# A change to a kernel

A Trainium2 kernel in raw Bass. Each change is traced through the code before it is run; then its result is given, and at the end why.

## The inputs

From the reference program:

~~~python
kernel_name = 'mk_rec_standalone_d1_rec_r8_043d27'
~~~

The reference program's inputs, by name, type and shape:

~~~text
r_numerical_input: float32 [2048, 13]
r_categorical_input: int32 [2048, 26]
L0_rec_emb_tables: float32 [26, 6250, 90]
L0_rec_cross_alphas: float32 [3, 2353]
L0_rec_cross_bias: float32 [3, 2353]
L0_rec_w1: float32 [1024, 2353]
L0_rec_b1: float32 [1024]
L0_rec_g1: float32 [1024]
L0_rec_be1: float32 [1024]
L0_rec_w2: float32 [512, 1024]
L0_rec_b2: float32 [512]
L0_rec_g2: float32 [512]
L0_rec_be2: float32 [512]
L0_rec_w3: float32 [256, 512]
L0_rec_b3: float32 [256]
L0_rec_bn_g: float32 [2609]
L0_rec_bn_b: float32 [2609]
L0_rec_wf: float32 [1, 2609]
L0_rec_bf: float32 [1]
~~~

## The kernel

This version passes the check below. Parts that the changes do not touch are left out, as marked.

~~~python
def wide_cross_mlp(nc, cat, num, table, vec, const, w1t, w2t, w3t, w3n, out):
    from contextlib import ExitStack
    import concourse.bass as bass
    from concourse import mybir
    f32, f16, bf16, i32 = mybir.dt.float32, mybir.dt.float16, mybir.dt.bfloat16, mybir.dt.int32
    ALU = mybir.AluOpType
    ACT = mybir.ActivationFunctionType
    AX = mybir.AxisListType
    PT = 128
    NT, V, E = table.shape
    B, NUM = num.shape
    D = NT * E + NUM
    TILES = B // PT
    C = 2 * PT
    CHUNKS = B // C
    KT = -(-D // PT)
    DP = KT * PT
    LAST = D - (KT - 1) * PT
    TWIN = PT // 2
    assert LAST <= TWIN
    L1, L2, L3 = w1t.shape[2], w2t.shape[2], w3t.shape[2]
    M1, M2, M3 = L1 // PT, L2 // PT, L3 // PT
    NB = 512
    N2 = B // NB
    TB = NB // PT
    GK = NB // PT
    GROUPS = -(-KT // GK)
    YK = NB // C
    YBLOCKS = -(-KT // YK)
    SLOTS = 6
    SHIFT = 4
    BN = 6
    EPS = 1e-05
    ROOM = 14
    TINY = 2.0 ** -100
    BIAS = 127 << 22
    EXPONENT = 0x7F800000
    SEEN1 = TILES // 2
    SEEN2 = N2 // 2
    HELD = 6
    READS = TILES - HELD
    BACK = HELD - 2
    assert M1 * PT == 2 * NB and TB * M1 * PT <= 2 * DP
    table_rows = table.rearrange("a b c -> (a b) c")
    x_spill = nc.dram_tensor("x_spill", (READS * PT, D), f32).ap()
    xt_spill = nc.dram_tensor("xt_spill", (BACK, PT, 2 * KT * PT), f16).ap()
    ay_spill = nc.dram_tensor("ay_spill", (KT, PT), f32).ap()
    h_spill = nc.dram_tensor("h_spill", (TILES, PT, 2 * M1 * PT), f16).ap()
    ctx = ExitStack()
    with ctx:
        def sb(name, shape, dt=f32):
            return ctx.enter_context(nc.sbuf_tensor(name, shape, dt))
        def pb(name, shape):
            return ctx.enter_context(nc.psum_tensor(name, shape, f32))
        def sem(name):
            return ctx.enter_context(nc.semaphore(name))
        W1_WORDS = KT * L1
        HW = M1 * PT
        STAGE = 4 * HW
        arena = sb("arena", [PT, W1_WORDS + STAGE])
        assert SHIFT * L1 <= STAGE
        def words(lo, n):
            return arena[:, lo:lo + n]
        w1 = words(0, W1_WORDS).bitcast(f16).rearrange("p (k s m) -> p k s m", k=KT, s=2)
# ... lines 65 to 70 left out
        nat = sb("nat", [PT, SLOTS, DP])
# ... lines 72 to 75 left out
        w2 = nat[:, 4:6, :].rearrange("p s f -> p (s f)")[:, 0:M1 * L2].bitcast(f16).rearrange(
            "p (k s m) -> p k s m", k=M1, s=2)
        assert M1 * L2 <= 2 * DP
        raw_f, wrap_f = (nat[:, SLOTS - 1, j * TILES * NT:(j + 1) * TILES * NT].rearrange(
            "p (t f) -> p t f", t=TILES) for j in range(2))
        raw = raw_f.bitcast(i32)
        ixf = nat[:, SLOTS - 1, 2 * TILES * NT:3 * TILES * NT].rearrange("p (t f) -> p t f", t=TILES)
        HBLOCK = TB * HW
        h1_place = [nat[:, 0:2, :].rearrange("p s f -> p (s f)")[:, 0:HBLOCK],
                    *(words(j * HBLOCK, HBLOCK) for j in range(N2 - 1))]
        h1b = [place.bitcast(f16).rearrange("p (t s k r) -> p t s k r", t=TB, s=2, k=M1) for place in h1_place]
        AT = (N2 - 1) * HBLOCK
        H2W = M2 * NB
        h2f = [words(AT + q * H2W, H2W).rearrange("p (m r) -> p m r", m=M2) for q in range(2)]
        AT += 2 * H2W
        w3_raw = words(AT + H2W, M2 * L3).rearrange("p (k m) -> p k m", k=M2)
        assert AT + H2W + M2 * L3 <= W1_WORDS and 2 * H2W <= STAGE and N2 == 4
        h2_place = [words(AT, H2W), words(W1_WORDS, H2W), words(W1_WORDS + H2W, H2W), words(HBLOCK, H2W)]
        h2p = [place.bitcast(f16).rearrange("p (s m r) -> p s m r", s=2, m=M2) for place in h2_place]
        w3 = squares_sb[:, 0:M2 * L3].bitcast(f16).rearrange("p (k s m) -> p k s m", k=M2, s=2)
        WN = M3 * L2
        w3o = words(2 * HBLOCK, WN)
        w3o_rest = words(2 * HBLOCK + WN, WN)
        w3o_p = [words(2 * HBLOCK + 2 * WN + i * WN // 2, WN // 2).bitcast(bf16).rearrange("p (m k) -> p m k", m=M3)
                 for i in range(3)]
        assert 4 * WN <= HBLOCK
        a_row = nat[:, 0, :]
        read_slots = [w2_raw[:, :, :].rearrange("p k m -> p (k m)")[:, 0:D], nat[:, 1, 0:D], words(0, D)]
        held = [*(nat[:, 2 + i, :].bitcast(f16).rearrange("p (s k r) -> p s k r", s=2, k=KT) for i in range(BACK)), *xT]
        vec_sb = sb("vec_sb", [PT, vec.shape[1]])
        const_sb = sb("const_sb", [PT, const.shape[1]])
        ident = const_sb[:, 0:PT]
        table_base = const_sb[:, PT:PT + NT]
        ones = sb("ones", [PT, PT])
        index = sb("index", [PT, TILES, NT], i32)
        part1 = sb("part1", [PT, 4])
# ... lines 112 to 152 left out
        shift3_tmp = spread[:, 1, 1, 0:L3]
# ... lines 154 to 158 left out
        mu2p = sb("mu2p", [PT, M2, 2], f16)
# ... lines 160 to 171 left out
        xa = sb("xa", [PT, TILES])
# ... lines 173 to 177 left out
        def take(n):
            at[0] += n
            return vec_sb[:, at[0] - n:at[0]]
# ... lines 181 to 190 left out
        side = pb("side", [PT, NB])
# ... lines 192 to 195 left out
        SH3, FIN_END, SH2, XA, AYT = 16, 20, 32, 52, PT
# ... lines 197 to 229 left out
        s_corr2, s_bias2 = sem("s_corr2"), sem("s_bias2")
        s_acc2 = sem("s_acc2")
        s_h2, s_h2h, s_h2st = sem("s_h2"), sem("s_h2h"), sem("s_h2st")
        s_h2l = sem("s_h2l")
        s_ay, s_ayt, s_ayrow, s_ayout, s_arow = sem("s_ay"), sem("s_ayt"), sem("s_ayrow"), sem("s_ayout"), sem("s_arow")
        s_fin1, s_fin1_ps, s_finc = sem("s_fin1"), sem("s_fin1_ps"), sem("s_finc")
        s_yask, s_ysum, s_ayp = sem("s_yask"), sem("s_ysum"), sem("s_ayp")
        s_w3e = sem("s_w3e")
        s_3ask, s_3sum, s_w3s = sem("s_3ask"), sem("s_3sum"), sem("s_w3s")
        s_fold2, s_w3h, s_w3l = sem("s_fold2"), sem("s_w3h"), sem("s_w3l")
        s_corr3 = sem("s_corr3")
        s_w3o, s_w3o_part, s_w3o_rest = sem("s_w3o"), [sem(f"s_w3o_part{i}") for i in range(3)], sem("s_w3o_rest")
        s_acc3, s_h3 = sem("s_acc3"), sem("s_h3")
        s_xin = [sem(f"s_xin{s}") for s in range(3)]
        s_xa = sem("s_xa")
        s_held = sem("s_held")
        s_fin_in, s_fin_out, s_a3, s_hd = sem("s_fin_in"), sem("s_fin_out"), sem("s_a3"), sem("s_hd")
        s_u, s_up = sem("s_u"), sem("s_up")
        s_z, s_zT, s_zo, s_out = sem("s_z"), sem("s_zT"), sem("s_zo"), sem("s_out")
        block = ctx.enter_context(nc.Block())
        STEPS = KT * M1
        SUM_H_AT, DOTS_AT, SPREAD_AT, SUM_W2_AT, SUM_2_AT = 18, 19, 95, 60, 40
        Y_EVEN, Y_ODD, Y_OWN = {34: 2, 56: 3, 72: 4, 98: 5, 122: 6}, {34: 7, 56: 8, 72: 9}, {132: 0, 143: 1}
        SHIFT2_AT = 110
        TURN_AT, TURN_OWN = {112: 0, 114: 1, 145: 2, 148: 3}, {2: 4}
        SUM_X_AT = 127
        EARLY = M1 - 3
        FIN_AT = 12
        def width(g):
            return min(GK, KT - GK * g)
        def place(t):
            return (t // 2) % 2, t % 2
        def turned(t):
            return YBLOCKS * (t // 2 + 1)
        start_banks = [*tp, *yb, side]
        def tp_bank(t, g):
            return start_banks[g] if t == 0 else tp[(t + g) % 2]
        def acc_bank(t, m):
            if t == 0:
                return acc[m // TB][:, (m % TB) * PT:(m % TB + 1) * PT]
            return acc[m % 2][:, 0:PT]
        def landed(t):
            return 16 * NT * (t // SLOTS + 1)
        @block.sync
        def _(sp):
# ... lines 275 to 281 left out
            def numerical(t):
                s = t % SLOTS
                sp.dma_start(nat[:, s, NT * E:D], num[t * PT:(t + 1) * PT, :]).then_inc(s_num[s], 16)
            def spill(t):
                s = t % SLOTS
                sp.wait_ge(s_gath[s], landed(t))
                sp.wait_ge(s_num[s], 16 * (t // SLOTS + 1))
                sp.dma_start(x_spill[t * PT:(t + 1) * PT, :], nat[:, s, 0:D]).then_inc(s_spill[s], 16)
            def turned_out(t):
                sp.wait_ge(s_lo, GROUPS * (t + 1))
                sp.dma_start(xt_spill[t - READS, :, :], xT_sb[:, (t % 2) * DP:(t % 2 + 1) * DP].bitcast(f16)).then_inc(s_xtout[t % 2], 16)
            def turned_in(i):
                sp.dma_start(nat[:, 2 + i, :].bitcast(f16), xt_spill[i, :, :]).then_inc(s_xtin[i], 16)
            def h_out(t):
                sp.wait_ge(s_hlo, 2 * (t + 1))
                sp.dma_start(h_spill[t, :, :], hp[t % 2].rearrange("p s m r -> p (s m r)")).then_inc(s_hout[t % 2], 16)
            def h_in(j):
                for q in range(2):
                    sp.wait_ge(s_hout[q], 16 * (TB // 2) * (j + 1))
                sp.dma_start(h1b[j].rearrange("p t s k r -> p t (s k r)"),
                             h_spill[TB * j:TB * (j + 1), :, :].rearrange("t p n -> p t n")).then_inc(s_h1in[j], 16)
            def x_in(i):
                sp.dma_start(read_slots[i % 3], x_spill[i * PT:(i + 1) * PT, :]).then_inc(s_xin[i % 3], 16)
            sp.wait_ge(s_pad, 1)
            for t in range(SLOTS):
                numerical(t)
            for t in range(TILES):
                if t < READS:
                    spill(t)
                u = t + 2
                if SLOTS <= u < TILES:
                    sp.wait_ge(s_yfill, turned(u - SLOTS))
                    numerical(u)
                if READS <= t < READS + BACK:
                    turned_out(t)
                if t:
# ... lines 318 to 327 left out
            x_in(0)
            sp.wait_ge(s_acc2, M2)
            x_in(1)
            sp.wait_ge(s_yfill, turned(TILES - 1))
            for i in range(2):
                sp.wait_ge(s_xtout[i % 2], 16 * (BACK // 2))
                turned_in(i)
            sp.wait_ge(s_ayrow, 1)
            sp.dma_start(ay_spill, ayT).then_inc(s_ayout, 16)
            sp.wait_ge(s_ayout, 16)
            sp.dma_start(a_row, ay_spill.rearrange("k p -> (k p)").unsqueeze(0).broadcast_to([PT, DP])).then_inc(s_arow, 16)
            sp.wait_ge(s_acc2, M2 * 2)
            x_in(2)
            for i in range(3, READS):
                sp.wait_ge(s_xa, i - 2)
                x_in(i)
            sp.wait_ge(s_acc2, M2 * N2)
            sp.dma_start(w3o, w3n.rearrange("p m k -> p (m k)")).then_inc(s_w3o, 16)
            for i in range(2, BACK):
                turned_in(i)
            sp.wait_ge(s_zo, 1)
            sp.dma_start(out.rearrange("(t p) o -> t (p o)", p=PT), zT).then_inc(s_out, 16)
            sp.wait_ge(s_out, 16)
        @block.gpsimd
        def _(pool):
            nc.gpsimd.memset(nat[:, :, NT * E:DP], 0.0).then_inc(s_pad, 1)
            pool.wait_ge(s_index, 1)
            for t in range(TILES):
                s = t % SLOTS
                if t == 1:
                    pool.wait_ge(s_index, 2)
                if t >= SLOTS:
                    pool.wait_ge(s_yfill, turned(t - SLOTS))
                for f in range(NT):
                    nc.gpsimd.indirect_dma_start(
                        nat[:, s, f * E:(f + 1) * E], None, table_rows,
                        bass.IndirectOffsetOnAxis(ap=index[:, t, f:f + 1], axis=0),
                    ).then_inc(s_gath[s], 16)
            for j in range(N2):
                for m in range(M2):
                    pool.wait_ge(s_h2h, M2 * j + m + 1)
                    nc.gpsimd.tensor_tensor(h2p[j][:, 1, m, :], h2f[j % 2][:, m, :], h2p[j][:, 0, m, :],
                                            ALU.subtract).then_inc(s_h2l, 1)
            flat = [part.rearrange("p m k -> p (m k)") for part in w3o_p]
            pool.wait_ge(s_w3o_part[0], 1)
            nc.gpsimd.tensor_tensor(w3o_rest, w3o, flat[0], ALU.subtract).then_inc(s_w3o_rest, 1)
            pool.wait_ge(s_w3o_part[1], 1)
            nc.gpsimd.tensor_tensor(flat[2], w3o_rest, flat[1], ALU.subtract).then_inc(s_w3o_part[2], 1)
        @block.scalar
        def _(act):
            def sum_squares(t):
                s = t % SLOTS
                act.wait_ge(s_gath[s], landed(t))
                act.wait_ge(s_num[s], 16 * (t // SLOTS + 1))
                twin = (KT - 1) * PT + TWIN
                nc.scalar.copy(nat[:, s, twin:twin + LAST], nat[:, s, D - LAST:D])
                nc.scalar.activation(squares[:, :], nat[:, s, 0:D], ACT.Square,
                                     accum_out=mx_x[:, t % 2:t % 2 + 1]).then_inc(s_askx, 1)
            def upper(t, g):
                p, j = place(t)
                if g == 0:
                    act.wait_ge(s_scale, t + 1)
                    if t >= 2:
                        act.wait_ge(s_acc, M1 * (t - 1))
                        if t - 2 >= READS:
                            act.wait_ge(s_xtout[t % 2], 16 * ((t - READS) // 2))
                act.wait_ge(s_tp, GROUPS * t + g + 1)
                n = width(g)
                nc.scalar.activation(xT[j][:, 0, GK * g:GK * g + n, :],
                                     tp_bank(t, g)[:, 0:n * PT].rearrange("p (k r) -> p k r", k=n),
                                     ACT.Copy, scale=sc_x[:, p, j:j + 1]).then_inc(s_hi, 1)
            def relu_h1(t, some):
                p, j = place(t)
                for m in some:
                    act.wait_ge(s_acc, M1 * t + m + 1 if t else TB * (m // TB + 1))
                    if m == 0 and t >= 2:
                        act.wait_ge(s_hlo, 2 * (t - 1))
                    nc.scalar.activation(hf[t % 2][:, m, :], acc_bank(t, m), ACT.Relu,
                                         bias=b1[:, m:m + 1], scale=iv_h[:, p, j:j + 1]).then_inc(s_h1, 1)
            def sum_squares_h(t):
                act.wait_ge(s_h1, M1 * (t + 1))
                nc.scalar.activation(squares[:, 0:HW], hf[t % 2].rearrange("p m r -> p (m r)"), ACT.Square,
                                     accum_out=mx_h[:, t % 2:t % 2 + 1]).then_inc(s_askh, 1)
            def upper_h(t):
                act.wait_ge(s_hscale, t + 1)
                if t >= 2:
                    act.wait_ge(s_hout[t % 2], 16 * (t // 2))
                nc.scalar.activation(hp[t % 2][:, 0, :, :], hf[t % 2], ACT.Copy,
                                     scale=sc_h[:, t:t + 1]).then_inc(s_hhi, 1)
            def park_h(t):
                act.wait_ge(s_lo, GROUPS * (t + 2))
                act.wait_ge(s_hhi, t + 1)
                for q in range(2):
                    nc.scalar.copy(tp[q][:, :].rearrange("p (m r) -> p m r", m=TB),
                                   hp[t % 2][:, 0, TB * q:TB * (q + 1), :]).then_inc(s_park, 1)
            def times_p(t):
                s = t % SLOTS
                act.wait_ge(s_rownum, t // 2 + 1)
                act.wait_ge(s_tp, GROUPS * (t + 1))
                if t < READS:
                    act.wait_ge(s_spill[s], 16 * (t // SLOTS + 1))
                nc.scalar.activation(nat[:, s, 0:D], nat[:, s, 0:D], ACT.Copy,
                                     scale=pqt[:, 0, t % 2:t % 2 + 1]).then_inc(s_times, 1)
            def spread_rows(c):
                act.wait_ge(s_bcast, c + 1)
                nc.scalar.copy(spread[:, c % 2, :, :], yb[0][:, :].rearrange("p (i r) -> p i r", i=2)).then_inc(s_spread, 1)
            def root(n, var, scale=1.0):
                act.wait_ge(s_var, n)
                nc.scalar.activation(bn_tmp[:, 1, 0:var.shape[1]], var, ACT.Sqrt, bias=eps[:, 0:1],
                                     scale=scale).then_inc(s_root, 1)
            def upper_w1(k):
                if k >= SHIFT:
                    act.wait_ge(s_w1l, k - SHIFT + 1)
                nc.scalar.activation(w1[:, k, 0, :], w1_raw[:, k, :], ACT.Copy,
                                     scale=sc_w1[:, 0:1]).then_inc(s_w1h, 1)
# ... lines 443 to 490 left out
            def upper_w2(k):
                act.wait_ge(s_fold1, 1 if k < EARLY else 2)
                if k == 0:
                    act.wait_ge(s_yfill, turned(TILES - 5))
                nc.scalar.activation(w2[:, k, 0, :], w2_raw[:, k, :], ACT.Copy, scale=s2[:, k:k + 1]).then_inc(s_w2h, 1)
            t = TILES - 1
            relu_h1(t, [5])
# ... lines 498 to 509 left out
            def relu_h2(j, m):
                act.wait_ge(s_acc2, M2 * j + m + 1)
                if j >= 2:
                    act.wait_ge(s_h2l, M2 * (j - 2) + m + 1)
                    act.wait_ge(s_h2st, M2 * (j - 2) + m + 1)
                for q in range(TB):
                    r = slice(q * PT, (q + 1) * PT)
                    last = nc.scalar.activation(h2f[j % 2][:, m, r], ring2[(M2 * j + m) % len(ring2)][:, r], ACT.Relu,
                                                bias=bias2[:, m:m + 1], scale=iv2[:, TB * j + q:TB * j + q + 1])
                last.then_inc(s_h2, 1)
            def upper_h2(j, m):
                if m == 0 and j == 1:
                    act.wait_ge(s_hlo, 2 * TILES)
                    for q in range(2):
                        act.wait_ge(s_hout[q], 16 * (TILES // 2))
                if m == 0 and j == N2 - 1:
                    act.wait_ge(s_acc2, M2 * 3)
                act.wait_ge(s_h2, M2 * j + m + 1)
                nc.scalar.copy(h2p[j][:, 0, m, :], h2f[j % 2][:, m, :]).then_inc(s_h2h, 1)
            def upper_w3(k):
                act.wait_ge(s_fold2, max(k, 1))
                nc.scalar.activation(w3[:, k, 0, :], w3_raw[:, k, :], ACT.Copy, scale=s3[:, k:k + 1]).then_inc(s_w3h, 1)
            act.wait_ge(s_bias2, 1)
            for j in range(N2 - 1):
                for m in range(M2):
                    relu_h2(j, m)
                    upper_h2(j, m)
                    if j == 1 and m == 1:
                        root(4, mvy[:, :, 1])
                    if j == 1 and m == 2:
                        act.wait_ge(s_ayt, 1)
                        nc.scalar.copy(ayT, side[0:KT, AYT:AYT + PT]).then_inc(s_ayrow, 1)
                    if j == 2 and m == 0:
                        root(5, mv2[:, :, 1], sq_h2[:, 0:1])
            j = N2 - 1
            relu_h2(j, 0)
            upper_h2(j, 0)
# ... lines 547 to 555 left out
            relu_h2(j, 3)
            root(8, mv2[:, 3:4, 1], sq_h2[:, 0:1])
            upper_w3(3)
            upper_h2(j, 3)
            act.wait_ge(s_w3o, 16)
            nc.scalar.copy(w3o_p[0].rearrange("p m k -> p (m k)"), w3o).then_inc(s_w3o_part[0], 1)
            act.wait_ge(s_w3o_rest, 1)
            nc.scalar.copy(w3o_p[1].rearrange("p m k -> p (m k)"), w3o_rest).then_inc(s_w3o_part[1], 1)
            root(9, mv3[:, :, 1], sq_w3[:, 0:1])
            nc.scalar.activation(warm[:, :], ones[:, 0:1], ACT.Sigmoid)
            act.wait_ge(s_zT, 1)
            nc.scalar.activation(zT, side[0:TILES, 0:PT], ACT.Sigmoid).then_inc(s_zo, 1)
        @block.vector
        def _(dve):
            v = nc.vector
            done = [0]
            def link(ins):
                done[0] += 1
                ins.then_inc(s_dve, 1)
                dve.wait_ge(s_dve, done[0])
            def largest(out, in_, axis=AX.X):
                return v.tensor_reduce(out, in_, axis, ALU.max, apply_absolute_value=True)
            def scale_of(col, squared=False):
                link(v.tensor_scalar(bound[:, :], col, TINY, None, ALU.max))
                bits = bound[:, :].bitcast(i32)
                if squared:
                    link(v.tensor_scalar(power[:, :], bits, EXPONENT, 1, ALU.bitwise_and, ALU.logical_shift_right))
                    link(v.tensor_scalar(power[:, :], power[:, :], float(BIAS), None, ALU.add))
                    bits = power[:, :]
                link(v.tensor_scalar(power[:, :], bits, EXPONENT, None, ALU.bitwise_and))
                link(v.reciprocal(rpower[:, :], power[:, :].bitcast(f32)))
            def weight_scale(col, sc, iv):
                scale_of(col)
                link(v.tensor_scalar(sc[:, :], rpower[:, :], 2.0 ** ROOM, None, ALU.mult))
                link(v.tensor_scalar(iv[:, :], power[:, :].bitcast(f32), 2.0 ** -ROOM, None, ALU.mult))
# ... lines 591 to 600 left out
            v.memset(eps[:, :], EPS)
            v.memset(ones[:, :], 1.0).then_inc(s_ones, 1)
            link(v.tensor_tensor(cc_tmp[:, 0, :], b0, alpha[:, :, 1], ALU.mult))
            link(v.tensor_tensor(cc_tmp[:, 1, :], b0, alpha[:, :, 2], ALU.mult))
# ... lines 605 to 622 left out
            def tile_scale(t):
                p, j = place(t)
                dve.wait_ge(s_sumx, t + 1)
                scale_of(tiny[:, SUM_X:SUM_X + 1], squared=True)
                v.tensor_scalar(sc_x[:, p, j:j + 1], rpower[:, :], 2.0 ** ROOM, None, ALU.mult)
                v.tensor_scalar(iv_x[:, t:t + 1], power[:, :].bitcast(f32), 2.0 ** -ROOM, None, ALU.mult)
                v.tensor_scalar(iv_h[:, p, j:j + 1], power[:, :].bitcast(f32), 2.0 ** -ROOM, iv_w1[:, 0:1],
                                ALU.mult, ALU.mult)
                link(v.tensor_scalar(iv_d[:, p, j:j + 1], power[:, :].bitcast(f32), 2.0 ** -ROOM, iv_al[:, 0:1],
                                     ALU.mult, ALU.mult))
                dve.sem_inc(s_scale, 1)
            def lower(t, g):
                p, j = place(t)
                dve.wait_ge(s_hi, GROUPS * t + g + 1)
                n = width(g)
                part = [xT[j][:, q, GK * g:GK * g + n, :] for q in range(2)]
                v.scalar_tensor_tensor(out=part[1], in0=tp_bank(t, g)[:, 0:n * PT].rearrange("p (k r) -> p k r", k=n),
                                       scalar=sc_x[:, p, j:j + 1], in1=part[0],
                                       op0=ALU.mult, op1=ALU.subtract).then_inc(s_lo, 1)
            def lower_w1(k):
                dve.wait_ge(s_w1h, k + 1)
                q, part = (slice(TWIN, PT), 0) if k == KT - 1 else (slice(0, PT), 1)
                v.scalar_tensor_tensor(out=w1[q, k, part, :], in0=w1_raw[q, k, :], scalar=sc_w1[q, 0:1],
                                       in1=w1[q, k, 0, :], op0=ALU.mult, op1=ALU.subtract).then_inc(s_w1l, 1)
            def hidden_scale(t):
                dve.wait_ge(s_sumh, t + 1)
                scale_of(tiny[:, SUM_H:SUM_H + 1], squared=True)
                v.tensor_scalar(sc_h[:, t:t + 1], rpower[:, :], 2.0 ** ROOM, None, ALU.mult)
                link(v.tensor_scalar(iv_hp[:, t:t + 1], power[:, :].bitcast(f32), 2.0 ** -ROOM, None, ALU.mult))
                dve.sem_inc(s_hscale, 1)
            def lower_h(t):
                if t < TILES - 2:
                    for q in range(2):
                        m = slice(TB * q, TB * (q + 1))
                        dve.wait_ge(s_park, 2 * t + q + 1)
                        v.scalar_tensor_tensor(out=hp[t % 2][:, 1, m, :], in0=hf[t % 2][:, m, :], scalar=sc_h[:, t:t + 1],
                                               in1=tp[q][:, :].rearrange("p (m r) -> p m r", m=TB),
                                               op0=ALU.mult, op1=ALU.subtract).then_inc(s_hlo, 1)
                else:
                    dve.wait_ge(s_hhi, t + 1)
                    v.scalar_tensor_tensor(out=hp[t % 2][:, 1, :, :], in0=hf[t % 2], scalar=sc_h[:, t:t + 1],
                                           in1=hp[t % 2][:, 0, :, :], op0=ALU.mult, op1=ALU.subtract).then_inc(s_hlo, 2)
            def h1_statistics(t, some):
                for m in some:
                    dve.wait_ge(s_h1, M1 * t + m + 1)
                    last = v.bn_stats(h1_stats[:, m, t * BN:(t + 1) * BN], hf[t % 2][:, m, :])
                return last
# ... lines 670 to 719 left out
                def write(out):
                    return v.scalar_tensor_tensor(out=out, in0=t[3], scalar=1.5, in1=t[4], op0=ALU.add, op1=ALU.mult)
                return write
            def aggregate(mv, stats, k):
                for j in range(k):
                    last = v.bn_aggr(mv[:, j, :], stats[:, j, :])
                return last
# ... lines 727 to 748 left out
            def second_bounds():
                dve.wait_ge(s_shift2, 1)
                link(v.tensor_tensor(shift2[:, :], side[:, SH2:SH2 + M2], b2, ALU.add))
                link(largest(part2[:, 1:2], shift2[:, :]))
                link(v.scalar_tensor_tensor(out=part2[:, 0:1], in0=part2[:, 0:1], scalar=float(B) ** 0.5,
                                            in1=part2[:, 1:2], op0=ALU.mult, op1=ALU.add))
                dve.sem_inc(s_shift2r, 1)
                dve.sem_inc(s_2ask, 1)
            def second_scale():
                dve.wait_ge(s_2sum, 1)
                weight_scale(tiny[:, SUM_2:SUM_2 + 1], sc_h2, iv_h2)
                link(v.tensor_tensor(sq_h2[:, :], iv_h2[:, :], iv_h2[:, :], ALU.mult))
                dve.sem_inc(s_h2s, 1)
# ... lines 762 to 764 left out
            def ask_w2():
                last = aggregate(mv1, h1_stats[:, :, 0:SEEN1 * BN], M1)
                link(over_root(1, last, mv1[:, :, 1], gw1[:, :])(mu1[:, :]))
                link(largest(mx_2[:, :], mu1[:, :]))
                v.tensor_scalar(mx_2[:, :], mx_2[:, :], (TILES / SEEN1) ** 0.5, None, ALU.mult).then_inc(s_w2ask, 1)
            def scale_w2():
                dve.wait_ge(s_w2sum, 1)
                weight_scale(tiny[:, SUM_W:SUM_W + 1], sc_w2, iv_w2)
                link(v.tensor_scalar(g1, g1, sc_w2[:, 0:1], None, ALU.mult))
                dve.sem_inc(s_w2s, 1)
# ... lines 775 to 809 left out
            def fold1(n, some):
                q = slice(some[0], some[-1] + 1)
                last = aggregate(mv1[:, q, :], h1_stats[:, q, :], len(some))
                over_root(n, last, mv1[:, q, 1], g1[:, q])(s2[:, q]).then_inc(s_fold1, 1)
                dve.wait_ge(s_fold1, n - 1)
            def lower_w2(some):
                for k in some:
                    dve.wait_ge(s_w2h, k + 1)
                    v.scalar_tensor_tensor(out=w2[:, k, 1, :], in0=w2_raw[:, k, :], scalar=s2[:, k:k + 1],
                                           in1=w2[:, k, 0, :], op0=ALU.mult, op1=ALU.subtract).then_inc(s_w2l, 1)
            def means1():
                link(v.tensor_scalar(mu1[:, :], mv1[:, :, 0], sc_mu[:, 0:1], None, ALU.mult))
                link(v.tensor_copy(mu1p[:, :, 0], mu1[:, :]))
                link(v.tensor_tensor(mu1p[:, :, 1], mu1[:, :], mu1p[:, :, 0], ALU.subtract))
            def scales2():
                link(v.reduce_max(iv_mu[:, :], iv_hp[:, :], axis=AX.X))
                link(v.reciprocal(sc_mu[:, :], iv_mu[:, :]))
                link(v.tensor_scalar(iv_corr[:, :], iv_mu[:, :], iv_w2[:, 0:1], -1.0, ALU.mult, ALU.mult))
                link(v.tensor_scalar(iv2[:, :], iv_hp[:, :], iv_w2[:, 0:1], sc_h2[:, 0:1], ALU.mult, ALU.mult))
            def bias_2():
                dve.wait_ge(s_corr2, 1)
                link(v.tensor_copy(corr2[:, :, :], side[:, 0:2 * M2].rearrange("p (m i) -> p m i", i=2)))
                link(v.tensor_tensor(corr2[:, :, 0], corr2[:, :, 0], corr2[:, :, 1], ALU.add))
                link(v.scalar_tensor_tensor(out=bias2[:, :], in0=corr2[:, :, 0], scalar=iv_corr[:, 0:1],
                                            in1=shift2[:, :], op0=ALU.mult, op1=ALU.add))
                link(v.tensor_scalar(bias2[:, :], bias2[:, :], sc_h2[:, 0:1], None, ALU.mult))
                dve.sem_inc(s_bias2, 1)
            def fold_block(g):
                dve.wait_ge(s_yfree, YBLOCKS * (CHUNKS - 1) + g + 1)
                return aggregate(mvy[:, YK * g:, :], y_stats[:, YK * g:, :], min(YK, KT - YK * g))
            def fold_y(last):
                over_root(4, last, mvy[:, :, 1], gy)(ay[:, :]).then_inc(s_ay, 1)
                dve.wait_ge(s_ay, 1)
                largest(mx_y[:, :], ay[:, :]).then_inc(s_yask, 1)
            def cross_constants():
                link(v.tensor_tensor(fin_tmp[:, 0, :], b0, ay[:, :], ALU.mult))
                link(v.tensor_tensor(fin_tmp[:, 1, :], b1x, ay[:, :], ALU.mult))
                link(v.tensor_tensor(fin_tmp[:, 3, :], mvy[:, :, 0], b2x, ALU.add))
                link(v.tensor_tensor(fin_tmp[:, 3, :], b2x, fin_tmp[:, 3, :], ALU.subtract))
                link(v.tensor_tensor(fin_tmp[:, 3, :], fin_tmp[:, 3, :], ay[:, :], ALU.mult))
                link(v.tensor_tensor(fin_tmp[:, 2, :], by, wy, ALU.mult))
                link(v.tensor_tensor(fin_tmp[:, 2, :], fin_tmp[:, 2, :], fin_tmp[:, 3, :], ALU.add))
                v.reduce_sum(fin_sum[:, 0:3], fin_tmp[:, 0:3, :], axis=AX.X).then_inc(s_fin1, 1)
# ... lines 853 to 865 left out
            def third_shift():
                link(v.tensor_scalar(shift3_tmp, w3_raw[:, 0, :], e2[:, 0:1], None, ALU.mult))
                for k in range(1, M2):
                    link(v.scalar_tensor_tensor(out=shift3_tmp, in0=w3_raw[:, k, :], scalar=e2[:, k:k + 1], in1=shift3_tmp,
                                                op0=ALU.mult, op1=ALU.add))
                dve.sem_inc(s_w3e, 1)
            reads = iter(range(READS))
            def read_out(n):
                for _ in range(n):
                    i = next(reads)
                    x = read_slots[i % 3]
                    dve.wait_ge(s_xin[i % 3], 16 * (i // 3 + 1))
                    v.tensor_tensor_reduce(out=x, in0=x, in1=a_row[:, 0:D],
                                           scale=1.0, scalar=0.0, op0=ALU.mult, op1=ALU.add,
                                           accum_out=xa[:, i:i + 1]).then_inc(s_xa, 1)
            def h2_statistics(j, some):
                for m in some:
                    dve.wait_ge(s_h2, M2 * j + m + 1)
                    last = v.bn_stats(h2_stats[:, m, j * BN:(j + 1) * BN], h2f[j % 2][:, m, :])
                    last.then_inc(s_h2st, 1)
            def ask_w3():
                dve.wait_ge(s_w3, 16)
                link(largest(gw2[:, :], w3_raw[:, :, :]))
                link(v.tensor_tensor(gw2[:, :], gw2[:, :], g2, ALU.mult))
                dve.wait_ge(s_h2st, M2 * SEEN2)
                last = aggregate(mv2, h2_stats[:, :, 0:SEEN2 * BN], M2)
                link(over_root(5, last, mv2[:, :, 1], gw2[:, :], sq_h2[:, 0:1])(gw2[:, :]))
                link(largest(mx_3[:, :], gw2[:, :]))
                v.tensor_scalar(mx_3[:, :], mx_3[:, :], (N2 / SEEN2) ** 0.5, None, ALU.mult).then_inc(s_3ask, 1)
            def scale_w3():
                dve.wait_ge(s_3sum, 1)
                weight_scale(tiny[:, SUM_3:SUM_3 + 1], sc_w3, iv_w3)
                link(v.tensor_tensor(iv_w3[:, :], iv_w3[:, :], iv_h2[:, :], ALU.mult))
                dve.sem_inc(s_w3s, 1)
                v.tensor_tensor(sq_w3[:, :], iv_w3[:, :], iv_w3[:, :], ALU.mult)
                link(v.tensor_scalar(g2, g2, sc_w3[:, 0:1], None, ALU.mult))
            def fold2(n, some):
                q = slice(some[0], some[-1] + 1)
                dve.wait_ge(s_h2st, M2 * (N2 - 1) + some[-1] + 1)
                last = aggregate(mv2[:, q, :], h2_stats[:, q, :], len(some))
                over_root(n, last, mv2[:, q, 1], g2[:, q], sq_h2[:, 0:1])(s3[:, q]).then_inc(s_fold2, 1)
                dve.wait_ge(s_fold2, n - 5)
                link(v.tensor_copy(mu2p[:, q, 0], mv2[:, q, 0]))
                v.tensor_tensor(mu2p[:, q, 1], mv2[:, q, 0], mu2p[:, q, 0], ALU.subtract)
            def lower_w3(some):
                for k in some:
                    dve.wait_ge(s_w3h, k + 1)
                    v.scalar_tensor_tensor(out=w3[:, k, 1, :], in0=w3_raw[:, k, :], scalar=s3[:, k:k + 1],
                                           in1=w3[:, k, 0, :], op0=ALU.mult, op1=ALU.subtract).then_inc(s_w3l, 1)
            def h3_statistics(q):
                j, m = divmod(q, M3)
                dve.wait_ge(s_acc3, q + 1)
                ins = v.bn_stats(h3_stats[:, m, j * BN:(j + 1) * BN], ring3[q % len(ring3)][:, :])
                ins.then_inc(s_h3, 1)
# ... lines 920 to 951 left out
            held_weights()
            dve.wait_ge(s_arow, 16)
            read_out(1)
            h2_statistics(1, [3])
# ... lines 956 to 973 left out
            for q in range(M3 * N2):
                h3_statistics(q)
                if q == len(ring3) - 1:
                    read_out(1)
            dve.wait_ge(s_h3, M3 * N2)
            last = aggregate(mv3, h3_stats, M3)
            write = over_root(9, last, mv3[:, :, 1], g3, sq_w3[:, 0:1])
            write(a3p[:, :, 0])
# ... lines 982 to 987 left out
            v.tensor_tensor(u_p[:, :, 0], u_sum[:, :], us3[:, :], ALU.mult)
            link(v.tensor_tensor(u[:, :], u_sum[:, :], us3[:, :], ALU.mult))
            v.tensor_tensor(u_p[:, :, 1], u[:, :], u_p[:, :, 0], ALU.subtract)
            link(v.tensor_tensor(u_rest[:, :], u[:, :], u_p[:, :, 0], ALU.subtract))
            v.tensor_tensor(u_p[:, :, 2], u_rest[:, :], u_p[:, :, 1], ALU.subtract).then_inc(s_up, 1)
            dve.wait_ge(s_held, 1)
            v.tensor_copy(xh[:, :, :], side[:, XA:XA + 2 * HELD].rearrange("p (t i) -> p t i", i=2))
            dve.wait_ge(s_corr3, 1)
            v.tensor_tensor(shift3[:, :], side[:, SH3:SH3 + M3], b3, ALU.add)
            link(v.tensor_copy(corr3[:, :, :], side[:, 0:2 * M3].rearrange("p (m i) -> p m i", i=2)))
            link(v.tensor_tensor(corr3[:, :, 0], corr3[:, :, 0], corr3[:, :, 1], ALU.add))
            link(v.tensor_scalar(corr3[:, :, 0], corr3[:, :, 0], iv_w3[:, 0:1], None, ALU.mult))
            link(v.tensor_tensor(bias3[:, :], shift3[:, :], corr3[:, :, 0], ALU.subtract))
            link(v.scalar_tensor_tensor(out=fin_h[:, 0, :], in0=mv3[:, :, 0], scalar=iv_w3[:, 0:1], in1=bias3[:, :],
                                        op0=ALU.mult, op1=ALU.add))
            link(v.tensor_tensor(fin_h[:, 0, :], bias3[:, :], fin_h[:, 0, :], ALU.subtract))
            link(v.tensor_tensor(fin_h[:, 0, :], fin_h[:, 0, :], a3[:, :], ALU.mult))
            link(v.tensor_tensor(fin_h[:, 2, :], fin_h[:, 1, :], fin_h[:, 0, :], ALU.add))
            v.reduce_sum(fin_part[:, 0:1], fin_h[:, 2, :], axis=AX.X).then_inc(s_fin_in, 1)
            link(v.tensor_tensor(xh[:, :, 0], xh[:, :, 0], xh[:, :, 1], ALU.add))
            link(v.tensor_scalar(xh[:, :, 0], xh[:, :, 0], iv_ay[:, 0:1], None, ALU.mult))
            dve.wait_ge(s_xa, READS)
            link(v.tensor_tensor(xa[:, READS:TILES], xh[:, :, 0], iv_x[:, READS:TILES], ALU.mult))
            link(v.tensor_tensor(z1[:, :], rows[:, 0, :], xa[:, :], ALU.mult))
            dve.wait_ge(s_fin_out, 1)
            link(v.tensor_copy(fin_c[:, 3:4], side[:, FIN_END:FIN_END + 1]))
            link(v.scalar_tensor_tensor(out=z3[:, :], in0=z1[:, :], scalar=fin_c[:, 3:4], in1=z2[:, :],
                                        op0=ALU.add, op1=ALU.add))
# ... lines 1016 to 1019 left out
        def _(pe):
            mm = nc.tensor.matmul
            def total(asked, n, col, numbers, given):
                pe.wait_ge(asked, n)
                w = numbers.shape[1]
                mm(tiny[:, col:col + w], ones[:, :], numbers, start=True, stop=True).then_inc(given, 1)
            def split_mm(out, w, x, first, last):
                mm(out, w(0), x(0), start=first, stop=False)
                mm(out, w(0), x(1), start=False, stop=False)
                return mm(out, w(1), x(0), start=False, stop=last)
            def mean_product(w, mu, kt, mt):
                for m in range(mt):
                    for k in range(kt):
                        q = slice(m * PT, (m + 1) * PT)
                        mm(side[:, 2 * m:2 * m + 2], w[:, k, 0, q], mu[:, k, :], start=(k == 0), stop=False)
                        last = mm(side[:, 2 * m:2 * m + 1], w[:, k, 1, q], mu[:, k, 0:1], start=False, stop=(k == kt - 1))
                return last
# ... lines 1037 to 1049 left out
            def turned_times(out, x, numbers, n, some):
                for k in some:
                    mm(out[:, 0:2 * n], x[:, 0, k, :], numbers(k, 2 * n), start=(k == 0), stop=False)
                    last = mm(out[:, 0:n], x[:, 1, k, :], numbers(k, n), start=False, stop=(k == KT - 1))
                return last
            def dots(t, g):
                if g == 0 and t % 2 == 0 and t:
                    pe.wait_ge(s_rownum, t // 2)
                if g == 0 and t == 2:
                    pe.wait_ge(s_shift2r, 1)
                o = 8 * (t % 2)
                last = turned_times(side[:, o:o + 8], xT[t % 2], lambda k, n: al[:, k, :, :].rearrange("p s i -> p (s i)")[:, 0:n], 3,
                                    range(GK * g, GK * g + width(g)))
                if t % 2 and g == GROUPS - 1:
                    last.then_inc(s_dots, 1)
            def spread_rows(c):
                pe.wait_ge(s_rownum, c + 1)
                if c:
                    pe.wait_ge(s_yfree, YBLOCKS * c - 1)
                for row in range(2):
                    for j in range(2):
                        o = row * C + j * PT
                        last = nc.tensor.transpose(yb[0][:, o:o + PT],
                                                   pqt[:, 1 + row, j:j + 1].broadcast_to([PT, PT]), ident)
                last.then_inc(s_bcast, 1)
            def turn_y(c, g):
                if g == 0:
                    pe.wait_ge(s_times, 2 * (c + 1))
                    pe.wait_ge(s_spread, c + 1)
                if c or g >= 2:
                    pe.wait_ge(s_yfree, YBLOCKS * c + g - 1)
                for k in range(min(YK, KT - YK * g)):
                    for j in range(2):
                        o, f = k * C + j * PT, (YK * g + k) * PT
                        last = nc.tensor.transpose(yb[g % 2][:, o:o + PT], nat[:, (2 * c + j) % SLOTS, f:f + PT], ident)
                last.then_inc(s_yfill, 1)
            def first(t, m, k, opens):
                x = xT[t % 2]
                out = acc_bank(t, m)
                q = slice(m * PT, (m + 1) * PT)
                if k < KT - 1:
                    split_mm(out, lambda s: w1[:, k, s, q], lambda s: x[:, s, k, :], opens, False)
                else:
                    mm(out, w1[:, k, 0, q], x[:, 0, k, :], start=False, stop=False)
                    mm(out, w1[:, k, 0, q], x[:, 1, k, :], start=False, stop=t > 0 or m % TB == TB - 1).then_inc(s_acc, 1)
            def between(t, n):
                if n == SUM_H_AT:
# ... lines 1097 to 1162 left out
            def second(j, k, m):
                last = split_mm(ring2[(M2 * j + m) % len(ring2)][:, :].rearrange("p (t r) -> p t r", t=TB),
                                lambda s: w2[:, k, s, m * PT:(m + 1) * PT],
                                lambda s: h1b[j][:, :, s, k, :], k == 0, k == M1 - 1)
                if k == M1 - 1:
                    last.then_inc(s_acc2, 1)
            for g in range(2):
                turn_y(CHUNKS - 1, g)
# ... lines 1171 to 1181 left out
            pe.wait_ge(s_fold1, 3)
            mean_product(w2, mu1p, M1, M2).then_inc(s_corr2, 1)
            for m in range(M2):
                if m:
# ... lines 1186 to 1188 left out
            for j in range(1, N2):
                pe.wait_ge(s_h1in[j], 16)
                for m in range(M2):
                    i = M2 * j + m
                    pe.wait_ge(s_h2, i - len(ring2) + 1)
                    for k in range(M1):
                        if j == 1 and m < 3 and k % 4 == 0 and 5 + 2 * m + k // 4 < YBLOCKS:
                            turn_y(CHUNKS - 1, 5 + 2 * m + k // 4)
                        if j == 1 and m == 3 and k == 0:
                            pe.wait_ge(s_ay, 1)
                            pe.wait_ge(s_bias2, 1)
                            nc.tensor.transpose(side[0:KT, AYT:AYT + PT], ay[:, :], ident).then_inc(s_ayt, 1)
                        if j == 1 and m == 3 and k == GROUPS:
                            pe.wait_ge(s_hscale, TILES)
# ... lines 1203 to 1208 left out
            def third(q, k):
                j, m = divmod(q, M3)
                if k == 0:
                    if q < len(ring3):
                        pe.wait_ge(s_h2, M2 * (N2 - 1) + max(q - 1, 0))
                    else:
                        pe.wait_ge(s_h3, q - len(ring3) + 1)
# ... lines 1216 to 1225 left out
            pe.wait_ge(s_w3l, M2)
            for q in range(M3 * N2):
                for k in range(3 if q < len(ring3) else 0, M2):
                    third(q, k)
            pe.wait_ge(s_ayp, 1)
            pe.wait_ge(s_ayrow, 1)
            for i in [*range(BACK, HELD), *range(BACK)]:
                if i < BACK:
                    pe.wait_ge(s_xtin[i], 16)
                last = turned_times(side[:, XA + 2 * i:XA + 2 * i + 2], held[i], lambda k, n: ay_p[:, k, 0:n], 1, range(KT))
            last.then_inc(s_held, 1)
            pe.wait_ge(s_w3s, 1)
            pe.wait_ge(s_w3e, 1)
            for m in range(M3):
                mm(side[:, SH3 + m:SH3 + m + 1], shift3_tmp[:, m * PT:(m + 1) * PT], ones[:, 0:1], start=True, stop=True)
            mean_product(w3, mu2p, M2, M3).then_inc(s_corr3, 1)
            pe.wait_ge(s_w3o_part[2], 1)
            pe.wait_ge(s_a3, 1)
            for k in range(M2):
                for m in range(M3):
                    for i in range(3):
                        last = mm(tiny[:, UP + 3 * k:UP + 3 * k + 3 - i], w3o_p[i][:, m, k * PT:(k + 1) * PT],
                                  a3p[:, m, 0:3 - i], start=(m == 0 and i == 0), stop=(m == M3 - 1 and i == 2))
            last.then_inc(s_u, 1)
            pe.wait_ge(s_up, 1)
            for t in range(TILES):
                j, r = t // TB, slice((t % TB) * PT, (t % TB + 1) * PT)
                if t == FIN_AT:
                    pe.wait_ge(s_fin_in, 1)
                    mm(side[:, FIN_END:FIN_END + 1], ones[:, :], fin_part[:, :], start=True, stop=True).then_inc(s_fin_out, 1)
                for k in range(M2):
                    for s in range(2):
                        last = mm(tiny[:, ZH + 3 * t:ZH + 3 * t + 3 - s], h2p[j][:, s, k, r], u_p[:, k, 0:3 - s],
                                  start=(k == 0 and s == 0), stop=(k == M2 - 1 and s == 1))
            last.then_inc(s_hd, 1)
            pe.wait_ge(s_z, 1)
            nc.tensor.transpose(side[0:TILES, 0:PT], z4[:, :], ident).then_inc(s_zT, 1)
def kernel(r_numerical_input, r_categorical_input, L0_rec_emb_tables, L0_rec_cross_alphas, L0_rec_cross_bias,
           L0_rec_w1, L0_rec_b1, L0_rec_g1, L0_rec_be1, L0_rec_w2, L0_rec_b2, L0_rec_g2, L0_rec_be2,
# ... lines 1265 to 1269 left out
    P = 128
    def columns(v):
        v = np.asarray(v).reshape(-1)
        n = -(-v.shape[0] // P)
        full = np.zeros((n * P,), v.dtype)
        full[:v.shape[0]] = v
        return full.reshape(n, P).T
    def weights(w, twins=False):
        w = np.asarray(w)
        kt = -(-w.shape[1] // P)
        full = np.zeros((kt * P, w.shape[0]), w.dtype)
        full[:w.shape[1]] = w.T
        if twins:
            last = (kt - 1) * P
            full[last + P // 2:last + P // 2 + w.shape[1] - last] = w.T[last:]
        return np.ascontiguousarray(full.reshape(kt, P, w.shape[0]).transpose(1, 0, 2))
# ... lines 1286 to 1307 left out
    args = [nc.dram_tensor(name, a.shape, mybir.dt.from_np(a.dtype), kind="ExternalInput").ap()
            for name, a in arrays.items()]
    out = nc.dram_tensor("out", (cat.shape[0], 1), mybir.dt.float32, kind="ExternalOutput").ap()
# ... lines 1311 to 1313 left out
~~~

## The check

Each version is built for the chip and then run in the instruction-level simulator with its race detector on. The run must end, and the outputs must be finite and agree with the reference within bounds. A version can fail by a data race, a semaphore race, a deadlock, NaN or inf, wrong values, a read of memory that it has not written, or a refusal by the build. The simulator fills memory that was never written with NaN and refuses most reads of bytes that still belong to an earlier tile. The race detector takes semaphore waits and drains, with what follows from them, as order. Queue order serves between TensorE's matmuls and transposes, except in the row-tile case below; on another engine it does not order a compute instruction's write after an earlier compute instruction's read, whatever the distance. It also counts as data races, when nothing orders them, two engines on one PSUM bank and 32-partition quadrant, reads included; two matmuls from different row tiles of one tiling mode into one bank and quadrant; and two Pool instructions in which different Q7 cores both read or both write the same 16 partitions, the cores being counted from each operand's start partition. A wait on an engine's compute instruction covers its earlier compute instructions. Most reads of SBUF or PSUM bytes last written under another tensor's name are refused, padding included.

## Change 1, to the kernel above

~~~diff
--- before.py
+++ after.py
@@ -37,8 +37,9 @@
     EXPONENT = 0x7F800000
     SEEN1 = TILES // 2
     SEEN2 = N2 // 2
-    HELD = 6
+    HELD = 4
     READS = TILES - HELD
+    SIDE_READS = 2
     BACK = HELD - 2
     assert M1 * PT == 2 * NB and TB * M1 * PT <= 2 * DP
     table_rows = table.rearrange("a b c -> (a b) c")
@@ -90,7 +91,9 @@
         AT += 2 * H2W
         w3_raw = words(AT + H2W, M2 * L3).rearrange("p (k m) -> p k m", k=M2)
         assert AT + H2W + M2 * L3 <= W1_WORDS and 2 * H2W <= STAGE and N2 == 4
-        h2_place = [words(AT, H2W), words(W1_WORDS, H2W), words(W1_WORDS + H2W, H2W), words(HBLOCK, H2W)]
+        h2_place = [words(AT, H2W), words(W1_WORDS, H2W), words(W1_WORDS + H2W, H2W),
+                    words(2 * (D + D % 2), H2W)]
+        assert 2 * (D + D % 2) + H2W <= 2 * HBLOCK
         h2p = [place.bitcast(f16).rearrange("p (s m r) -> p s m r", s=2, m=M2) for place in h2_place]
         w3 = squares_sb[:, 0:M2 * L3].bitcast(f16).rearrange("p (k s m) -> p k s m", k=M2, s=2)
         WN = M3 * L2
@@ -101,6 +104,7 @@
         assert 4 * WN <= HBLOCK
         a_row = nat[:, 0, :]
         read_slots = [w2_raw[:, :, :].rearrange("p k m -> p (k m)")[:, 0:D], nat[:, 1, 0:D], words(0, D)]
+        side_slots = [words(D + D % 2, D), nat[:, 4, 0:D]]
         held = [*(nat[:, 2 + i, :].bitcast(f16).rearrange("p (s k r) -> p s k r", s=2, k=KT) for i in range(BACK)), *xT]
         vec_sb = sb("vec_sb", [PT, vec.shape[1]])
         const_sb = sb("const_sb", [PT, const.shape[1]])
@@ -242,6 +246,7 @@
         s_acc3, s_h3 = sem("s_acc3"), sem("s_h3")
         s_xin = [sem(f"s_xin{s}") for s in range(3)]
         s_xa = sem("s_xa")
+        s_sin, s_smul, s_ssum = [sem(f"s_sin{i}") for i in range(SIDE_READS)], sem("s_smul"), sem("s_ssum")
         s_held = sem("s_held")
         s_fin_in, s_fin_out, s_a3, s_hd = sem("s_fin_in"), sem("s_fin_out"), sem("s_a3"), sem("s_hd")
         s_u, s_up = sem("s_u"), sem("s_up")
@@ -300,6 +305,9 @@
                     sp.wait_ge(s_hout[q], 16 * (TB // 2) * (j + 1))
                 sp.dma_start(h1b[j].rearrange("p t s k r -> p t (s k r)"),
                              h_spill[TB * j:TB * (j + 1), :, :].rearrange("t p n -> p t n")).then_inc(s_h1in[j], 16)
+            def side_in(i):
+                r = READS - SIDE_READS + i
+                sp.dma_start(side_slots[i], x_spill[r * PT:(r + 1) * PT, :]).then_inc(s_sin[i], 16)
             def x_in(i):
                 sp.dma_start(read_slots[i % 3], x_spill[i * PT:(i + 1) * PT, :]).then_inc(s_xin[i % 3], 16)
             sp.wait_ge(s_pad, 1)
@@ -338,13 +346,15 @@
             sp.dma_start(a_row, ay_spill.rearrange("k p -> (k p)").unsqueeze(0).broadcast_to([PT, DP])).then_inc(s_arow, 16)
             sp.wait_ge(s_acc2, M2 * 2)
             x_in(2)
-            for i in range(3, READS):
+            for i in range(3, READS - SIDE_READS):
                 sp.wait_ge(s_xa, i - 2)
                 x_in(i)
+                if i == 5:
+                    sp.wait_ge(s_acc2, M2 * 3)
+                    side_in(0)
             sp.wait_ge(s_acc2, M2 * N2)
             sp.dma_start(w3o, w3n.rearrange("p m k -> p (m k)")).then_inc(s_w3o, 16)
-            for i in range(2, BACK):
-                turned_in(i)
+            side_in(1)
             sp.wait_ge(s_zo, 1)
             sp.dma_start(out.rearrange("(t p) o -> t (p o)", p=PT), zT).then_inc(s_out, 16)
             sp.wait_ge(s_out, 16)
@@ -363,7 +373,13 @@
                         nat[:, s, f * E:(f + 1) * E], None, table_rows,
                         bass.IndirectOffsetOnAxis(ap=index[:, t, f:f + 1], axis=0),
                     ).then_inc(s_gath[s], 16)
+            def side_read(i):
+                pool.wait_ge(s_arow, 16)
+                pool.wait_ge(s_sin[i], 16)
+                nc.gpsimd.tensor_tensor(side_slots[i], side_slots[i], a_row[:, 0:D], ALU.mult).then_inc(s_smul, 1)
             for j in range(N2):
+                if j == N2 - 1:
+                    side_read(0)
                 for m in range(M2):
                     pool.wait_ge(s_h2h, M2 * j + m + 1)
                     nc.gpsimd.tensor_tensor(h2p[j][:, 1, m, :], h2f[j % 2][:, m, :], h2p[j][:, 0, m, :],
@@ -373,6 +389,7 @@
             nc.gpsimd.tensor_tensor(w3o_rest, w3o, flat[0], ALU.subtract).then_inc(s_w3o_rest, 1)
             pool.wait_ge(s_w3o_part[1], 1)
             nc.gpsimd.tensor_tensor(flat[2], w3o_rest, flat[1], ALU.subtract).then_inc(s_w3o_part[2], 1)
+            side_read(1)
         @block.scalar
         def _(act):
             def sum_squares(t):
@@ -529,6 +546,10 @@
             def upper_w3(k):
                 act.wait_ge(s_fold2, max(k, 1))
                 nc.scalar.activation(w3[:, k, 0, :], w3_raw[:, k, :], ACT.Copy, scale=s3[:, k:k + 1]).then_inc(s_w3h, 1)
+            def side_sum(i):
+                act.wait_ge(s_smul, i + 1)
+                nc.scalar.activation(side_slots[i], side_slots[i], ACT.Copy,
+                                     accum_out=xa[:, READS - SIDE_READS + i:READS - SIDE_READS + i + 1]).then_inc(s_ssum, 1)
             act.wait_ge(s_bias2, 1)
             for j in range(N2 - 1):
                 for m in range(M2):
@@ -559,9 +580,11 @@
             upper_h2(j, 3)
             act.wait_ge(s_w3o, 16)
             nc.scalar.copy(w3o_p[0].rearrange("p m k -> p (m k)"), w3o).then_inc(s_w3o_part[0], 1)
+            side_sum(0)
             act.wait_ge(s_w3o_rest, 1)
             nc.scalar.copy(w3o_p[1].rearrange("p m k -> p (m k)"), w3o_rest).then_inc(s_w3o_part[1], 1)
             root(9, mv3[:, :, 1], sq_w3[:, 0:1])
+            side_sum(1)
             nc.scalar.activation(warm[:, :], ones[:, 0:1], ACT.Sigmoid)
             act.wait_ge(s_zT, 1)
             nc.scalar.activation(zT, side[0:TILES, 0:PT], ACT.Sigmoid).then_inc(s_zo, 1)
@@ -869,7 +892,7 @@
                     link(v.scalar_tensor_tensor(out=shift3_tmp, in0=w3_raw[:, k, :], scalar=e2[:, k:k + 1], in1=shift3_tmp,
                                                 op0=ALU.mult, op1=ALU.add))
                 dve.sem_inc(s_w3e, 1)
-            reads = iter(range(READS))
+            reads = iter(range(READS - SIDE_READS))
             def read_out(n):
                 for _ in range(n):
                     i = next(reads)
@@ -991,8 +1014,8 @@
             link(v.tensor_tensor(u_rest[:, :], u[:, :], u_p[:, :, 0], ALU.subtract))
             v.tensor_tensor(u_p[:, :, 2], u_rest[:, :], u_p[:, :, 1], ALU.subtract).then_inc(s_up, 1)
             dve.wait_ge(s_held, 1)
+            dve.wait_ge(s_corr3, 1)
             v.tensor_copy(xh[:, :, :], side[:, XA:XA + 2 * HELD].rearrange("p (t i) -> p t i", i=2))
-            dve.wait_ge(s_corr3, 1)
             v.tensor_tensor(shift3[:, :], side[:, SH3:SH3 + M3], b3, ALU.add)
             link(v.tensor_copy(corr3[:, :, :], side[:, 0:2 * M3].rearrange("p (m i) -> p m i", i=2)))
             link(v.tensor_tensor(corr3[:, :, 0], corr3[:, :, 0], corr3[:, :, 1], ALU.add))
@@ -1006,7 +1029,8 @@
             v.reduce_sum(fin_part[:, 0:1], fin_h[:, 2, :], axis=AX.X).then_inc(s_fin_in, 1)
             link(v.tensor_tensor(xh[:, :, 0], xh[:, :, 0], xh[:, :, 1], ALU.add))
             link(v.tensor_scalar(xh[:, :, 0], xh[:, :, 0], iv_ay[:, 0:1], None, ALU.mult))
-            dve.wait_ge(s_xa, READS)
+            dve.wait_ge(s_xa, READS - SIDE_READS)
+            dve.wait_ge(s_ssum, SIDE_READS)
             link(v.tensor_tensor(xa[:, READS:TILES], xh[:, :, 0], iv_x[:, READS:TILES], ALU.mult))
             link(v.tensor_tensor(z1[:, :], rows[:, 0, :], xa[:, :], ALU.mult))
             dve.wait_ge(s_fin_out, 1)
@@ -1234,11 +1258,6 @@
                     pe.wait_ge(s_xtin[i], 16)
                 last = turned_times(side[:, XA + 2 * i:XA + 2 * i + 2], held[i], lambda k, n: ay_p[:, k, 0:n], 1, range(KT))
             last.then_inc(s_held, 1)
-            pe.wait_ge(s_w3s, 1)
-            pe.wait_ge(s_w3e, 1)
-            for m in range(M3):
-                mm(side[:, SH3 + m:SH3 + m + 1], shift3_tmp[:, m * PT:(m + 1) * PT], ones[:, 0:1], start=True, stop=True)
-            mean_product(w3, mu2p, M2, M3).then_inc(s_corr3, 1)
             pe.wait_ge(s_w3o_part[2], 1)
             pe.wait_ge(s_a3, 1)
             for k in range(M2):
@@ -1247,6 +1266,11 @@
                         last = mm(tiny[:, UP + 3 * k:UP + 3 * k + 3 - i], w3o_p[i][:, m, k * PT:(k + 1) * PT],
                                   a3p[:, m, 0:3 - i], start=(m == 0 and i == 0), stop=(m == M3 - 1 and i == 2))
             last.then_inc(s_u, 1)
+            pe.wait_ge(s_w3s, 1)
+            pe.wait_ge(s_w3e, 1)
+            for m in range(M3):
+                mm(side[:, SH3 + m:SH3 + m + 1], shift3_tmp[:, m * PT:(m + 1) * PT], ones[:, 0:1], start=True, stop=True)
+            mean_product(w3, mu2p, M2, M3).then_inc(s_corr3, 1)
             pe.wait_ge(s_up, 1)
             for t in range(TILES):
                 j, r = t // TB, slice((t % TB) * PT, (t % TB + 1) * PT)
~~~

### Trace

1. The hunks, in order:
   - `HELD` 6→4, so `READS` 10→12 and `BACK` 4→2. `SIDE_READS = 2` is new.
   - `h2_place[3]` moves in `arena`.
   - `side_slots` are new: `arena` and `nat[:, 4]`.
   - Four new semaphores: `s_sin[0..1]`, `s_smul`, `s_ssum`.
   - SP gains `side_in`, a wait inside the read loop, and loses `turned_in(2..)`.
   - Pool multiplies in `side_read`. ScalarE sums into `xa` in `side_sum`.
   - VectorE reads ten tiles, waits `s_ssum`, and reads `side` only after `s_corr3`.
   - On TensorE the shift3 and `s_corr3` block moves behind the `s_u` matmuls.

2. Sizes. `M1*PT == 2*NB` gives M1 = 8, HW = 1024, HBLOCK = 4096. N2 = 4 gives B = 2048 and TILES = 16. Y blocks 0 to 9 appear, so YBLOCKS = 10 and KT is 19 or 20. M2 is 4 (`upper_w3(3)`, `relu_h2(j, 3)`), so H2W = 2048. D is at least 18·128+1 = 2305 for KT = 19. With KT = 20 it is at most 2496, since `LAST <= TWIN`. The new assert needs 2(D + D%2) + 2048 ≤ 8192, or at most 3072 for the rounded D. It holds.

3. Arena overlap, with rounded D called R. `read_slots[2]` is 0..D, `side_slots[0]` is R..R+D, and `h2_place[3]` is 2R..2R+2048, under 8192. They are disjoint. `w3o` and its parts start at 8192, and `h2f` at 12288. Earlier owners are h1b[1] (0..4096) and h1b[2] (4096..8192). Does `side_in(0)` overwrite h1b[2] too early? It runs after `sp.wait_ge(s_acc2, M2 * 3)`, when every matmul of j = 0, 1, 2 is complete. `upper_h2(3, 0)` waits for the same 12. Both closed.

4. `side_slots[1]` is `nat[:, 4, 0:D]`, where `w2` lies. `side_in(1)` follows `s_acc2 >= 16`, the last `second` matmul. `mean_product(w2, ...)` was issued earlier on TensorE, and the wait covers it. `held` no longer touches slot 4: it is nat 2, nat 3, xT[0], xT[1].

5. Spilling tiles 10 and 11. `spill(10)` uses slot 4 and `spill(11)` slot 5, both raising `s_spill` to 32. Could the increment of `spill(10)` meet the 16 wait of `times_p(4)`? `spill(10)` waits for the gathers of tile 10, which wait for `turned(4)`, hence `s_times`, hence `times_p(4)` past its wait. No. `times_p(10)` now waits for 32 before scaling in place, so raw x is saved. `upper_w2(0)` waits `turned(11)`, behind both spills.

6. The DRAM read of rows 10 and 11: is it after their write? SP has waited `s_yfill >= turned(15)` = 80 before `side_in`. That needs `s_times`, which ScalarE gives after its `s_spill` waits. Ordered, for `x_spill[10]` and `[11]` alike.

7. Turned tiles. `turned_out` runs at t = 12 and 13, to `xt_spill[0]` and `[1]`, one increment of 16 on each `s_xtout`. `upper(14, 0)` waits 16·((14−12)//2) = 16, and t = 15 also 16. `turned_in(0)` and `(1)` wait 16·(2//2) = 16. Tiles 14 and 15 stay in xT[0] and xT[1], matching held[2] and held[3]. TensorE's order is i = 2, 3, 0, 1, with `s_xtin` waits on 0 and 1. The columns are 52..60 of `side`, and `xa[:, 12:16]` takes `iv_x[:, 12:16]`. The indices agree.

8. Read counts. `reads` covers 0..9 as it did before, and SP supplies 3..9. The total of `read_out` calls, ten before, still fits. `s_xa` reaches 10, `s_ssum` 2. ScalarE fills columns 10 and 11, which are rows 10 and 11 of `x_spill`. All sixteen columns have writers before `z1`.

9. Does the SP wait after `x_in(5)` close a cycle? x_in(6) now needs `s_acc2 >= 12`. TensorE's i = 11 waits `s_h2 >= 12 − len(ring2)`. For a ring of 4 that is 8, all of j = 1, which needs no VectorE h2 statistics. For 3 it is 9, needing `s_h2st >= 1`. Six reads are available to VectorE meanwhile. The VectorE lines between are partly left out, so the exact interleaving is not visible. The printed dependencies show no cycle.

10. Pool `side_read(0)` comes before the j = 3 subtractions. It needs `s_arow` and `s_sin[0]`, and the latter needs three reads plus `s_acc2` 12. Neither depends on j = 3's `s_h2l`: ScalarE's j = 3 relus need `s_h2l` only to 8. `side_read(1)` follows Pool's last w3o work and needs nothing from ScalarE beyond `s_w3o_part[1]`, already given.

11. ScalarE. `side_sum(0)` waits `s_smul >= 1`, raised before Pool's j = 3 work. `side_sum(1)` stands after `root(9)`, whose VectorE partner comes before the `s_ssum` wait. `s_z` comes later still. No cycle. `s_smul` has one producer queue, and Pool instructions start on the same partitions, so core k's ranges match. Pool's operands are SBUF fp32, legal for it. Copy with an accumulator output is legal: the Trainium skill's page on ScalarE activation tables says the accumulator output works the same whichever table is read.

12. Who writes `side_slots` and `a_row` before the reads? DMA, under the names `arena` and `nat`, with full-count waits. Pool overwrites its own input in place. ScalarE waits for Pool. VectorE's concurrent reads of `a_row` are read against read in SBUF.

13. The moved PSUM block. After `s_u`, TensorE writes `side` while VectorE works on `tiny`. `side` is a full `[PT, NB]` fp32 tile, one bank by itself. VectorE's next `side` read is behind both `s_held` and `s_corr3`, so the previous gap between the `xh` copy and the corr3 matmuls is gone. The next TensorE write into `side` is `FIN_END`, behind `s_fin_in`, which follows all three `side` reads. ZH matmuls wait `s_up`, after the u reads. Nothing collides.

14. Waits of the moved block: `s_w3s` and `s_w3e` move with it. Before the change they had to be reached without `s_u`, so asking later cannot block. Could `w3`, `mu2p` or `shift3_tmp` be overwritten in between? No printed line writes them after the folds and `lower_w3`, and `side_sum` writes only its slots and `xa`. `xh` is copied unlinked, but linked VectorE instructions follow before its in-place add and cover it.

15. Space: two stored fp16 tile buffers become none new in SBUF, since both side slots reuse existing tensors. Four semaphores are added. The new assert's sum is not near its limit.

16. Weighing. The riskiest new access is the DMA into `side_slots[0]` across h1b[1] and h1b[2], closed by `sp.wait_ge(s_acc2, M2 * 3)`. The remaining doubt is the partly hidden VectorE order against SP's new wait. A pass is forecast.

Verdict before the run: it passes the check (chance of passing: 85 in 100).

### Result

The version passed the check. It also gave the right result on a Trainium2 chip.

## Why change 1 passed

A near version failed with a data race:

~~~text
PsumBankConflict: PSUM bank conflict (core 0): DVE READ(side) and the earlier PE WRITE(side) both use PSUM bank 6, partitions 0-31, and nothing orders them: the earlier instruction is PE instruction #9200 and engine DVE is only synchronized with PE instructions through #9182.
Prior Instruction I-14915 :  PE Matmult out=[dt.float32@side_set+2:[[512, 128], [1, 1]]] in=[dt.float16@mu2p_set+6:[[8, 128], [1, 1]], dt.float16@squares_sb_set+1920:[[2354, 128], [1, 128]]] start_tensor_calc=False stop_tensor_calc=True tile_size=(128, 128) tile_position=(0, 0)  update:S[s_corr3]++1
[cut]
~~~

From that version to this one:

~~~diff
--- before.py
+++ after.py
@@ -1015,6 +1015,6 @@
             v.tensor_tensor(u_p[:, :, 2], u_rest[:, :], u_p[:, :, 1], ALU.subtract).then_inc(s_up, 1)
             dve.wait_ge(s_held, 1)
+            dve.wait_ge(s_corr3, 1)
             v.tensor_copy(xh[:, :, :], side[:, XA:XA + 2 * HELD].rearrange("p (t i) -> p t i", i=2))
-            dve.wait_ge(s_corr3, 1)
             v.tensor_tensor(shift3[:, :], side[:, SH3:SH3 + M3], b3, ALU.add)
             link(v.tensor_copy(corr3[:, :, :], side[:, 0:2 * M3].rearrange("p (m i) -> p m i", i=2)))
~~~

The place most easily broken is the shared `side` bank. The change moves the shift3 matmuls and `mean_product(w3, mu2p, M2, M3)` behind the matmuls that raise `s_u`. They can then run while VectorE copies `side[:, XA:XA + 2 * HELD]` into `xh`. The columns differ, but both accesses are to one PSUM bank.

In this version `dve.wait_ge(s_corr3, 1)` stands before that copy, so all 18 matmuls are complete first. The near version waited only for `s_held` there. Its message names a DVE READ of `side` against the PE Matmult that updates `s_corr3`, both in bank 6, with DVE synchronized through #9182 while the write is #9200. With M3 = 2, the moved block is 2 + 2·4·2 = 18 matmuls, so #9182 is likely the last `s_u` matmul.

The kernel before the change also copied `xh` before waiting for `s_corr3`. There the block preceded the `s_u` matmuls. VectorE's wait on `s_u`, likely in the left-out lines before `u_p`, covered it, because a wait on an engine's compute instruction covers its earlier compute instructions. The move took that cover away.

The rule comes from the check and the message. The Trainium skill's PSUM page also makes a TensorE write and a VectorE read on one bank and quadrant a collision, disjoint columns included.

The trace in hindsight. Step 13 decided it: it found that the next `side` read stands behind both `s_held` and `s_corr3`, and that `FIN_END` waits for `s_fin_in`. One phrase there is false: "the previous gap between the `xh` copy and the corr3 matmuls". That kernel passed, so the pair was ordered, likely through `s_u`. The step missed that the move itself creates the need for the earlier wait.

The pass settles step 9's open doubt about SP's new wait. Steps 8 and 9 rested partly on left-out lines: the total of `read_out` calls, the length of `ring2` and VectorE's order. The other counts checked hold: `turned(15)` = 80, `s_spill` 32, `s_xtout` 16, and `s_h2l` 8.

To carry over. When TensorE matmuls move behind the instruction whose semaphore another engine already awaits, check that engine's reads of the same PSUM bank and quadrant, other columns included. The old wait no longer covers the moved writes.
